# A change to a kernel

A Trainium2 kernel in raw Bass. Each change is traced through the code before it is run; then its result is given, and at the end why.

## The inputs

From the reference program:

~~~python
kernel_name = 'mk_flamingo_gated_d2_seqx_r8_9b69f9'
~~~

The reference program's inputs, by name, type and shape:

~~~text
x: float32 [32, 64, 128]
ctx_1024: float32 [32, 64, 128]
g_xattn: float32 [2]
g_ffn: float32 [2]
L0_xattn_Wq: float32 [128, 128]
L0_xattn_bq: float32 [128]
L0_xattn_Wk: float32 [128, 128]
L0_xattn_bk: float32 [128]
L0_xattn_Wv: float32 [128, 128]
L0_xattn_bv: float32 [128]
L0_xattn_Wo: float32 [128, 128]
L0_xattn_bo: float32 [128]
L0_ffn_Wr: float32 [128, 8]
L0_ffn_W1: float32 [8, 128, 512]
L0_ffn_b1: float32 [8, 512]
L0_ffn_W2: float32 [8, 512, 128]
L0_ffn_b2: float32 [8, 128]
L1_xattn_Wq: float32 [128, 128]
L1_xattn_bq: float32 [128]
L1_xattn_Wk: float32 [128, 128]
L1_xattn_bk: float32 [128]
L1_xattn_Wv: float32 [128, 128]
L1_xattn_bv: float32 [128]
L1_xattn_Wo: float32 [128, 128]
L1_xattn_bo: float32 [128]
L1_ffn_w_gate: float32 [352, 128]
L1_ffn_w_up: float32 [352, 128]
L1_ffn_w_down: float32 [128, 352]
~~~

## The kernel

This version passes the check below. Parts that the changes do not touch are left out, as marked.

~~~python
from contextlib import ExitStack
import numpy as np
import concourse.bass as bass
from concourse import mybir
F32 = mybir.dt.float32
I32 = mybir.dt.int32
ALU = mybir.AluOpType
ACT = mybir.ActivationFunctionType
AX = mybir.AxisListType.X
P = 128
B, S, D = 32, 64, 128
TILES = B * S // P
H, HD = 16, 8
E, FF, TOPK = 8, 512, 2
FC = FF // P
MLP = 352
MT = 3
BLK = 16
FINE = 2.0 ** 22
EPS = 1e-5
G4 = TILES // 4
PAIRS = TILES // 2
RPT = 2
MOE_TILES = (B * TOPK + E * (RPT - 1)) // RPT
SLOTS = RPT * MOE_TILES
NCOL = max(B, MOE_TILES)
NONE = B
WEXP = FF + FC * D + FC
DFT = 32
SPARE = RPT
ROWS = B + SPARE
RADIX = 64
FAR = 3.0e38
RPC = 4
CODES = SLOTS // RPC
CODE_MAX = RADIX ** RPC - 1
TOP4 = 4
_COLS = [
    ("ident", P), ("wk0", D), ("wk0r", D), ("wq0", D), ("wq0r", D), ("cos", S), ("sin", S), ("wv0", D),
    ("bias0", 4), ("gate", 4), ("half", TILES),
    ("wo0", 2 * D), ("bv_col", 32), ("wo_t", D), ("wr", E), ("iota_e", E), ("iota_s", SLOTS), ("spare", SLOTS), ("iota_j", MOE_TILES), ("before_b", B), ("ones", P),
    ("bcol", 1), ("before_e", E), ("upto_e", E), ("b2", D),
    ("dft", P), ("wq1", D), ("wk1", D), ("wv1", D), ("bias1", 3), ("heads", 15 * H), ("idft_p", P), ("idft_r", P),
    ("iota_t", S), ("dft_g", 2 * P), ("wo1", D), ("idft_o", P), ("bo1", D),
]
COL = {}
# ... lines 47 to 50 left out
NPAR = _n
NPAR_A = COL["wo0"][0]
class Steps:
    def __init__(self, eng, sem):
        self.eng, self.sem, self.base, self.n = eng, sem, 0, 0
    def at(self, base):
        self.base, self.n = base, 0
    def did(self, ins):
        ins.then_inc(self.sem, 1)
        self.n += 1
        return ins
    def mark(self, ins):
        self.did(ins)
        return self.base + self.n
    def after(self, count):
        self.eng.wait_ge(self.sem, count)
    def settle(self):
        self.eng.wait_ge(self.sem, self.base + self.n)
    def step(self, ins):
        self.did(ins)
        self.settle()
def build(nc, a):
    with ExitStack() as ctx:
        def sb(name, cols, dt=F32):
            return ctx.enter_context(nc.sbuf_tensor("s_" + name, [P] + list(cols), dt))
# ... lines 76 to 84 left out
        ps = ctx.enter_context(nc.psum_tensor("ps", [P, 8, 512], F32))
        def shaped(v, shape):
            if len(shape) == 1:
                return v
            names = "abcdef"[:len(shape)]
            return v.rearrange(f"p ({' '.join(names)}) -> p {' '.join(names)}", **dict(zip(names, shape)))
        def carve(start, *shape):
            return shaped(region[:, start:start + int(np.prod(shape))], shape)
        taken = [0]
        def sm(*shape):
            lo = taken[0]
            taken[0] += int(np.prod(shape))
            return shaped(small[:, lo:taken[0]], shape)
        def pc(name, parts=P):
            lo, hi = COL[name]
            return par[0:parts, lo:hi]
        def tile(v, t):
            return v[:, t, :] if isinstance(t, int) else v[:, bass.ds(t, 1), :].rearrange("p a d -> p (a d)")
        ctxT = shaped(ctxS[:, 0:B * S], (B, S))
        acc = shaped(ctxS[:], (ROWS, S))
# ... lines 105 to 122 left out
        NW = 2 * MT * P + MLP
        NB_W = NW // BLK
# ... lines 125 to 155 left out
        NH = MLP // BLK
        hmx, hsc, hin = ([sm(2 * NH) for _ in range(3)] for _ in range(3))
        assert taken[0] <= 2000, taken[0]
        names = """ld_par ld_x0 ld_x1 ld_ctx0 ld_ctx1 ld_rest ld_ctxn ld_wall ld_ffn kbd_first kbd_second kbd_done spare_zero vbd_zero vbd_half hmask_ready bias_rows bias_product bias_ready x_biased gates preloaded
        ve_ready pow_done rstd_ready xn_a xn_a_late dve_a proj rope_half rope_sum v_done v_used tr1 tr1_used
        s_done mx_done s_sub exp_done tp_done pt_done pv_done rl_done an_done at_done at_copied y_done x1_done
        xn_b xn_b_late tr2 tr2_used pool_sums pooled_ready route_mm route_in dve_r ld_ready le_ready experts_ready packed_ready acc_ready
        cf_done cf_used kv_done kv_used kv_biased
        w0 w1 w2 w3 w4 w5 xg_done h_done hg_done y2_done acc_done
        wsc_ready wabs_ready wv_ready wm_ready wq_ready wq_tr wq_used bo_scaled bo_added
        x2_tr x2_done xn_c xf_done xf_used q_done q_used pp_done hs_done hs_read hs_turned cf_ready corr_done corr_read
        dve_c lead_ready lead_exp lags_ready lags_turned gx_ready g_done of_done of_ready
        y1_done y1_ready o_done x3_done
        xn_d xv_done xm_done xd_done xq_done xqt_done xqt_used gu_done sg_done hh_done hv_done hm_done hd_done hq_done ht_done ht_used dn_done x4_done out_done dve_d""".split()
        m = {n: ctx.enter_context(nc.semaphore(n)) for n in names}
# ... lines 171 to 184 left out
        def normalise(eng, g0, g1, done, nth):
            eng.wait_ge(m["rstd_ready"], nth)
            for t in range(g0, g1):
                if eng is nc.scalar:
                    ins = eng.activation(xn[:, t, :], x[:, t, :], ACT.Identity, bias=shift[:, t:t + 1], scale=rstd[:, t:t + 1])
                else:
                    ins = eng.tensor_scalar(xn[:, t, :], x[:, t, :], rstd[:, t:t + 1], shift[:, t:t + 1], ALU.mult, ALU.add)
                ins.then_inc(done, 1)
        def powers(pool, g0, g1):
            ln["pool"] += 1
            pool.wait_ge(m["ve_ready"], 2 * ln["pool"])
            pool.tensor_tensor(rstd[:, g0:g1], ve[:, g0:g1], pc("half")[:, g0:g1], ALU.pow).then_inc(m["pow_done"], 1)
            pool.wait_ge(m["pow_done"], ln["pool"])
            pool.tensor_tensor(shift[:, g0:g1], negmean[:, g0:g1], rstd[:, g0:g1], ALU.mult).then_inc(m["rstd_ready"], 1)
        def blocks(z):
            return z.rearrange("p (n k) -> p n k", k=BLK)
        def spread(z, nblk):
            return z.unsqueeze(2).broadcast_to([P, nblk, BLK])
        def fp4_scale(eng, st, src, nblk, amax, sc, inv, v):
            st.step(eng.tensor_reduce(amax, blocks(src), AX, ALU.max, apply_absolute_value=True))
            st.step(eng.tensor_scalar(sc, amax, FINE / 6.0, FINE * 1e-12, ALU.mult, ALU.max))
            st.step(eng.reciprocal(inv, sc))
            return fp4_shrunk(eng, blocks(v), blocks(src), spread(inv, nblk))
        def fp4_shrunk(eng, out, src, inv):
            return eng.scalar_tensor_tensor(out, src, 1.0 - 2.0 ** -24, inv, ALU.mult, ALU.mult)
        def fp4_off(eng, out, mag, z):
            return eng.scalar_tensor_tensor(out, mag, 1.5, z, ALU.max, ALU.subtract)
        def fp4_round(eng, st, v, mag, diff):
            st.step(fp4_off(eng, diff, mag, v))
            return fp4_off(eng, diff, mag, diff)
        def fp4_unscale(eng, diff, sc, nblk, out):
            return eng.tensor_tensor(blocks(out), blocks(diff), spread(sc, nblk), ALU.mult)
        @block.sync
        def _(sp):
            xs = a["x"].rearrange("(t u) s d -> (u s) t d", u=2)
            sp.dma_start(par[:, 0:NPAR_A], a["par"][:, 0:NPAR_A]).then_inc(m["ld_par"], 16)
            for h in range(2):
                cols, ts = slice(B * S // 2 * h, B * S // 2 * (h + 1)), slice(TILES // 2 * h, TILES // 2 * (h + 1))
                sp.dma_start(ctxS[:, cols], a["ctxT"][:, cols]).then_inc(ctx_sem[h], 16)
                sp.dma_start(x[:, ts, :], xs[:, ts, :]).then_inc(x_sem[h], 16)
            sp.dma_start(par[:, NPAR_A:NPAR], a["par"][:, NPAR_A:NPAR]).then_inc(m["ld_rest"], 16)
            sp.dma_start(ctxN[:], a["ctx"].rearrange("(t u) s d -> (u s) t d", u=2)).then_inc(m["ld_ctxn"], 16)
            for e in range(E):
                sp.dma_start(wall[:, e, :], a["wall"][e]).then_inc(m["ld_wall"], 16)
            sp.wait_ge(m["x1_done"], TILES)
            sp.dma_start(wnat, a["ffn"]).then_inc(m["ld_ffn"], 16)
            sp.wait_ge(m["ld_wall"], 16 * E)
            sp.wait_ge(m["experts_ready"], 1)
            def feed(j):
                e = sp.value_load(experts[0:1, j:j + 1], min_val=0, max_val=E - 1)
                if j >= 6:
                    sp.wait_ge(m["y2_done"], j - 5)
                sp.dma_start(wbuf[j % 6], wall[:, bass.ds(e, 1), :].rearrange("p a w -> p (a w)")).then_inc(w_sem[j % 6], 16)
            for j in range(MOE_TILES):
                feed(j)
            out = a["out"].rearrange("(q t u) s d -> q (u s) t d", t=2, u=2)
            for q in range(PAIRS):
                sp.wait_ge(m["x4_done"], q + 1)
                sp.dma_start(out[q], x[:, 2 * q:2 * q + 2, :]).then_inc(m["out_done"], 16)
            sp.wait_ge(m["out_done"], 16 * PAIRS)
        @block.gpsimd
        def _(pool):
# ... lines 247 to 251 left out
            def bias_rows():
                pool.wait_ge(m["ld_rest"], 16)
                pool.tensor_copy(bvrep, pc("bv_col")[:, H:H + 1].broadcast_to([P, P])).then_inc(m["bias_rows"], 1)
                pool.tensor_copy(borow, pc("ident")[:, H:H + 1].broadcast_to([P, P])).then_inc(m["bias_rows"], 1)
            def head_blocks(g):
                pool.wait_ge(m["rope_sum"], g + 1)
                pool.wait_ge(m["s_done"], 4 * (g - 1))
                cols = kT[:, 8 * g:8 * g + 8, :].rearrange("p b s -> p (b s)")
                for j in range(8):
                    pool.tensor_scalar(kbd[g % 2][:, j, :], cols, hmask[:, j:j + 1], None, ALU.mult).then_inc(m["kbd_done"], 1)
            pool.wait_ge(m["hmask_ready"], 2)
            for r in range(2 * G4):
# ... lines 264 to 266 left out
                pool.wait_ge(m["rope_half"], 2 * (r + 1))
                dst = (kT if r < G4 else qT)[:, 8 * (r % G4):8 * (r % G4) + 8, :]
                pool.tensor_tensor(dst, rt[r % 2][0], rt[r % 2][1], ALU.add).then_inc(m["rope_sum"], 1)
                if r == 3:
                    bias_rows()
            def bias_added(g):
                pool.wait_ge(m["xn_a_late" if g >= 2 else "xn_a"], 4 * (g % 2) + 4)
                pool.wait_ge(m["bias_ready"], 1)
                pool.tensor_tensor(x[:, 4 * g:4 * g + 4, :], x[:, 4 * g:4 * g + 4, :],
                                   bout.unsqueeze(1).broadcast_to([P, 4, D]), ALU.add).then_inc(m["x_biased"], 1)
# ... lines 277 to 317 left out
            for g in range(G4):
                powers(pool, 4 * g, 4 * g + 4)
            for q in range(PAIRS):
                if q == 6:
                    powers(pool, 0, 4)
# ... lines 323 to 325 left out
            def x_unscale(g):
                pool.wait_ge(m["xd_done"], g + 1)
                fp4_unscale(pool, qd[g % 2], xsc[g % 2], 4 * D // BLK, qv[g % 2]).then_inc(m["xq_done"], 1)
# ... lines 329 to 332 left out
            x_unscale(1)
            for q in range(PAIRS + 1):
                g = q // 2 + 2
                if q >= 1:
# ... lines 337 to 340 left out
                    fp4_unscale(pool, hd[u], hsc[(q - 1) % 3], 2 * NH, hq[u].rearrange("p a n -> p (a n)")).then_inc(m["hq_done"], 1)
                if g < G4 and q % 2 == 1:
                    x_unscale(g)
        @block.scalar
        def _(act):
            def preload(function):
                act.activation(spare, pc("gate")[:, 0:1], function).then_inc(m["preloaded"], 1)
                preloads.append(function)
                act.wait_ge(m["preloaded"], len(preloads))
# ... lines 350 to 352 left out
            def values_kept(r):
                act.wait_ge(m["v_done"], r + 1)
                for half in range(2):
                    rows = slice(S * half, S * half + S)
                    src = ps[rows, 4 + r % 2, :].rearrange("p (b c h d) -> p b c h d", b=4, c=8, h=2)[:, :, :, half, :]
                    lo = (HD + 1) * half
                    act.copy(vbd[rows, 4 * r:4 * r + 4, :, lo:lo + HD], src).then_inc(m["v_used"], 1)
            def x_transposed(g):
                act.wait_ge(m["tr1"], g + 1)
                act.copy(xt[:, 512 * g:512 * g + 512], ps[:, 6 + g % 2, :]).then_inc(m["tr1_used"], 1)
            act.wait_ge(m["vbd_zero"], 2)
            act.wait_ge(m["vbd_half"], 2)
# ... lines 365 to 369 left out
            def second_blocks(first):
                act.wait_ge(m["hmask_ready"], 2)
                act.wait_ge(m["rope_sum"], 2)
                cols = kT[:, 8:16, :].rearrange("p b s -> p (b s)")
                for j in range(first, first + 4):
                    act.activation(kbd[1][:, j, :], cols, ACT.Identity, scale=hmask[:, j:j + 1]).then_inc(m["kbd_second"], 1)
# ... lines 376 to 383 left out
            def exponent(t):
                act.wait_ge(m["s_sub"], t + 1)
                act.activation(pr[t % 2], ssub[t % 2].rearrange("p h s -> p (h s)"), ACT.Exp, scale=scale).then_inc(m["exp_done"], 1)
            def probs_turned(t):
                for half in range(2):
                    act.wait_ge(m["tp_done"], 2 * t + (half + 1))
                    act.copy(pT[t % 2][:, 4 * half:4 * half + 4, :].rearrange("p a c -> p (a c)"),
                             ps[:, 4 + half, :]).then_inc(m["pt_done"], 1)
            def output_turned(t):
                act.wait_ge(m["at_done"], t + 1)
                act.copy(anT[t % 2], ps[:, 6 + t % 2, 2 * P:3 * P]).then_inc(m["at_copied"], 1)
# ... lines 395 to 405 left out
            def context_turned(g):
                act.wait_ge(m["cf_done"], g + 1)
                act.copy(ctxF[:, 512 * g:512 * g + 512], ps[:, 4 + g % 2, :]).then_inc(m["cf_used"], 1)
            def tokens_turned(g):
                act.wait_ge(m["tr2"], g + 1)
                act.copy(xt[:, 512 * g:512 * g + 512], ps[:, 6 + g % 2, :]).then_inc(m["tr2_used"], 1)
# ... lines 412 to 421 left out
            for g in range(2 * G4):
                act.wait_ge(m["kv_done"], g + 1)
                rows = slice(8 * (g % G4), 8 * (g % G4) + 8)
                plain, swapped = (kf, kfs) if g < G4 else (vf, vfs)
                src = ps[:, 6 + g % 2, :].rearrange("p (b c s) -> p b c s", c=2, s=DFT)
                act.copy(plain[:, rows], src)
# ... lines 428 to 430 left out
            def gelu(j):
                act.wait_ge(m["h_done"], j + 1)
                for c in range(FC):
                    ins = act.activation(hg[j % 3][:, c, :], ps[:, j % 3, RPT * S * c:RPT * S * (c + 1)], ACT.Gelu,
                                         bias=wbuf[j % 6][:, FF + FC * D + c:FF + FC * D + c + 1])
                ins.then_inc(m["hg_done"], 1)
# ... lines 437 to 442 left out
            for g in range(3):
                act.wait_ge(m["wq_tr"], g + 1)
                dst = wdT.rearrange("p c d -> p (c d)") if g == 2 else wguT[:, MT * P * g:MT * P * (g + 1)]
                act.copy(dst, ps[:, 6 + g % 2, 0:MT * P]).then_inc(m["wq_used"], 1)
            def x_turned(g):
                act.wait_ge(m["xf_done"], g + 1)
                act.copy(xf[:, 512 * g:512 * g + 512], ps[:, 2 * (g % 2), :]).then_inc(m["xf_used"], 1)
            def q_turned(g):
                act.wait_ge(m["q_done"], g + 1)
                act.copy(qf[:, 8 * g:8 * g + 8].rearrange("p b c s -> p (b c s)"), ps[:, 2 * (g % 2) + 1, :]).then_inc(m["q_used"], 1)
            def heads_turned(k):
                act.wait_ge(m["hs_done"], k + 1)
                act.copy(cfs, ps[:, 4:6, 0:P]).then_inc(m["hs_read"], 1)
                act.wait_ge(m["hs_turned"], k + 1)
                act.copy(cfT.rearrange("p a b -> p (a b)"), ps[:, 6, 0:2 * P]).then_inc(m["cf_ready"], 1)
            def exp_lead(k):
                act.wait_ge(m["lead_ready"], k + 1)
                act.activation(ec, lead, ACT.Exp).then_inc(m["lead_exp"], 1)
            def turn_gx(k):
                act.wait_ge(m["lags_turned"], k + 1)
                if k:
                    act.wait_ge(m["g_done"], 4 * k)
                act.copy(gx, ps[:, 6, 0:P].rearrange("p (t h) -> p t h", h=H).unsqueeze(3).broadcast_to([P, TILES // 2, H, HD])
                         ).then_inc(m["gx_ready"], 1)
            def y1_turned(g):
                act.wait_ge(m["y1_done"], g + 1)
                act.copy(y1.rearrange("p a b -> p (a b)"), ps[:, 2, :]).then_inc(m["y1_ready"], 1)
            normalise(act, 0, 4, m["xn_c"], 7)
            normalise(act, 4, 8, m["xn_c"], 8)
            x_turned(0)
            normalise(act, 8, 12, m["xn_c"], 9)
            x_turned(1)
            q_turned(0)
            normalise(act, 12, 16, m["xn_c"], 10)
            x_turned(2)
            q_turned(1)
            x_turned(3)
            q_turned(2)
            q_turned(3)
            preload(ACT.Exp)
            heads_turned(0)
            exp_lead(0)
            heads_turned(1)
            turn_gx(0)
            exp_lead(1)
            turn_gx(1)
            y1_turned(0)
            y1_turned(1)
            def turned_x(g):
                act.wait_ge(m["xqt_done"], g + 1)
                if g >= 2:
                    act.wait_ge(m["gu_done"], 4 * (g - 1))
                act.copy(xqT[g % 2], ps[:, 0, :]).then_inc(m["xqt_used"], 1)
            def silu(q):
                act.wait_ge(m["gu_done"], 2 * q + 2)
                act.activation(sg[q % 2], ps[:, 1:3, 0:MLP], ACT.Silu).then_inc(m["sg_done"], 1)
            def magnitude(q):
                act.wait_ge(m["hv_done"], q + 1)
                if q >= 2:
                    act.wait_ge(m["hd_done"], q - 1)
                act.activation(hm[q % 2], hh[q % 2].rearrange("p a n -> p (a n)"), ACT.Abs, scale=FINE).then_inc(m["hm_done"], 1)
            def x_magnitude(g):
                act.wait_ge(m["xv_done"], g + 1)
                if g >= 2:
                    act.wait_ge(m["xd_done"], g - 1)
                act.activation(qm[g % 2], qv[g % 2], ACT.Abs, scale=FINE).then_inc(m["xm_done"], 1)
            y1_turned(2)
            normalise(act, 0, 4, m["xn_d"], 11)
            y1_turned(3)
            normalise(act, 4, 8, m["xn_d"], 12)
            x_magnitude(0)
            preload(ACT.Silu)
            normalise(act, 8, 12, m["xn_d"], 13)
            turned_x(0)
            x_magnitude(1)
            silu(0)
            normalise(act, 12, 16, m["xn_d"], 14)
            turned_x(1)
            for q in range(PAIRS + 1):
                g = q // 2 + 2
                if q + 1 < PAIRS:
                    silu(q + 1)
                if q < PAIRS:
                    magnitude(q)
                if g < G4 and q % 2 == 0:
                    x_magnitude(g)
                if q >= 1:
                    act.wait_ge(m["ht_done"], q)
                    act.copy(hT[(q - 1) % 2].rearrange("p a k b -> p a (k b)"), ps[:, 5:7, 0:MT * P]).then_inc(m["ht_used"], 1)
                if q in (2, 4):
                    turned_x(q // 2 + 1)
        @block.vector
        def _(dve):
            st = Steps(dve, m["dve_a"])
            dve.memset(vbd[0:S, :, :, HD + 1:2 * HD + 2], 0.0).then_inc(m["vbd_zero"], 1)
            dve.memset(vbd[0:S, :, :, HD:HD + 1], 1.0).then_inc(m["vbd_zero"], 1)
            dve.wait_ge(m["ld_par"], 16)
            dve.tensor_reduce(hsum, pc("ident").rearrange("p (h d) -> p h d", d=HD), AX, ALU.add).then_inc(m["hmask_ready"], 1)
            dve.wait_ge(m["hmask_ready"], 1)
            dve.tensor_tensor(hmask, hsum[:, 0:8], hsum[:, 8:H], ALU.add).then_inc(m["hmask_ready"], 1)
            for r in range(2 * G4):
                if r == 2:
                    for h in range(2):
                        dve.wait_ge(x_sem[h], 16)
                        ln_stats(dve, st, 8 * h, 8 * h + 8)
                col = COL["bias0"][0] + (2 if r < G4 else 0)
                dve.wait_ge(m["proj"], r + 1)
                if r >= 2:
                    dve.wait_ge(m["rope_sum"], r - 1)
                for j, table in enumerate(("cos", "sin")):
                    dve.scalar_tensor_tensor(
                        rt[r % 2][j], ps[:, 2 * (r % 2) + j, :].rearrange("p (b s) -> p b s", s=S), par[:, col + j:col + j + 1],
                        pc(table).unsqueeze(1).broadcast_to([P, 8, S]), ALU.add, ALU.mult).then_inc(m["rope_half"], 1)
                if r in (2, 5):
                    dve.wait_ge(m["rope_sum"], 1)
                    dve.wait_ge(m["hmask_ready"], 2)
                    for j in range(0 if r == 2 else 4, 4 if r == 2 else 8):
                        dve.tensor_scalar(kbd[0][:, j, :], kT[:, 0:8, :].rearrange("p b s -> p (b s)"), hmask[:, j:j + 1], None,
                                          ALU.mult).then_inc(m["kbd_first"], 1)
                if r == 3:
                    normalise(dve, TILES // 2, TILES, m["xn_a_late"], 2)
            def scores(u):
                return ps[:, 2 * u:2 * u + 2, :].rearrange("p a (h k) -> p (a h) k", k=S)
            def values_out(u):
                return ps[:, 6 + u, 0:H * (HD + 1)].rearrange("p (h d) -> p h d", d=HD + 1)
            def row_max(t):
                dve.wait_ge(m["s_done"], t + 1)
                dve.tensor_reduce(mx[t % 2], scores(t % 2), AX, ALU.max).then_inc(m["mx_done"], 1)
            def subtract(t):
                dve.wait_ge(m["mx_done"], t + 1)
                if t >= 2:
                    dve.wait_ge(m["exp_done"], t - 1)
                else:
                    dve.wait_ge(m["rope_sum"], 2 * G4 - 1 + t)
                dve.tensor_tensor(ssub[t % 2], scores(t % 2), mx[t % 2].unsqueeze(2).broadcast_to([P, H, S]),
                                  ALU.subtract).then_inc(m["s_sub"], 1)
            def inverse_sums(t):
                dve.wait_ge(m["pv_done"], t + 1)
                dve.reciprocal(rl[t % 2], values_out(t % 2)[:, :, HD]).then_inc(m["rl_done"], 1)
            def divide(t):
                dve.wait_ge(m["rl_done"], t + 1)
                dve.tensor_tensor(an[t % 2].rearrange("p (h d) -> p h d", d=HD), values_out(t % 2)[:, :, 0:HD],
                                  rl[t % 2].unsqueeze(2).broadcast_to([P, H, HD]), ALU.mult).then_inc(m["an_done"], 1)
            def add_out(t):
                dve.wait_ge(m["y_done"], t + 1)
                dve.wait_ge(m["x_biased"], t // 4 + 1)
                dve.scalar_tensor_tensor(x[:, t, :], ps[:, 6 + t % 2, 3 * P:4 * P], tg[:, 0:1], x[:, t, :],
                                         ALU.mult, ALU.add).then_inc(m["x1_done"], 1)
            row_max(0)
            subtract(0)
            dve.wait_ge(m["gates"], 1)
            dve.wait_ge(m["bias_product"], 1)
            dve.tensor_scalar(bout, ps[:, 4, 0:D], tg[:, 0:1], None, ALU.mult).then_inc(m["bias_ready"], 1)
            row_max(1)
            subtract(1)
# ... lines 598 to 676 left out
            def rows_of(i):
                code = dve.value_load(packed[0:1, i:i + 1], min_val=0, max_val=CODE_MAX)
                return [((code // RADIX ** k) % RADIX).with_bounds(min_val=0, max_val=ROWS - 1) for k in range(RPC)]
            def collect(j, rows):
                dve.wait_ge(m["y2_done"], j + 1)
                if j:
                    dve.wait_ge(m["acc_done"], RPT * j)
                for k, b in enumerate(rows):
                    row = acc[:, bass.ds(b, 1), :].rearrange("p a s -> p (a s)")
                    w = wB[:, RPT * j + k:RPT * j + k + 1]
                    dve.scalar_tensor_tensor(row, ps[:, 4 + j % 2, S * k:S * k + S], w, row, ALU.mult, ALU.add).then_inc(m["acc_done"], 1)
            rows = rows_of(0)
            for i in range(CODES):
                collect(2 * i, rows[0:RPT])
                ahead = rows_of(i + 1) if i + 1 < CODES else None
                collect(2 * i + 1, rows[RPT:RPC])
                rows = ahead
                if i == 1:
                    dve.wait_ge(m["ld_ffn"], 16)
                    sr.did(dve.tensor_reduce(wmx, blocks(wnat), AX, ALU.max, apply_absolute_value=True))
                if i == 2:
                    sr.settle()
# ... lines 699 to 705 left out
            def group(z, g):
                return z[:, 4 * g:4 * g + 4, :].rearrange("p t d -> p (t d)")
            def moe_out(g):
                dve.wait_ge(m["x2_tr"], g + 1)
                dve.scalar_tensor_tensor(group(x, g), ps[:, 4 + g % 2, :], tg[:, 1:2], group(x, g),
                                         ALU.mult, ALU.add).then_inc(m["x2_done"], 1)
                dve.wait_ge(m["x2_done"], g + 1)
                ln_stats(dve, dc, 4 * g, 4 * g + 4)
            def products(g):
                rows = slice(8 * g, 8 * g + 8)
                dve.wait_ge(m["q_used"], g + 1)
                dc.step(dve.tensor_scalar(qf[:, rows, 0, 0], qf[:, rows, 0, 0], b64[:, 0:1], None, ALU.add))
                dve.wait_ge(m["kv_biased"], 2)
                for z, k in ((pp, kf), (pq, kfs)):
                    dve.tensor_tensor(z[:, rows].rearrange("p b c s -> p (b c s)"), qf[:, rows].rearrange("p b c s -> p (b c s)"),
                                      k[:, rows].rearrange("p b c s -> p (b c s)"), ALU.mult).then_inc(m["pp_done"], 1)
# ... lines 722 to 740 left out
            def roll_values(q):
                dve.wait_ge(m["kv_biased"], 4)
                dve.wait_ge(m["g_done"], q + 1)
                gps = ps[:, q % 2, :].rearrange("p (t z c) -> p t z c", t=2, z=2)
                for z, (o, v) in enumerate(((of1, vf), (of2, vfs))):
                    dve.tensor_tensor(o[:, 2 * q:2 * q + 2, :], gps[:, :, z, :],
                                      v[:, 4 * q:4 * q + 4].rearrange("p (t u) c s -> p t (u c s)", t=2), ALU.mult).then_inc(m["of_done"], 1)
            def bias_added(g):
                dve.wait_ge(m["bo_scaled"], 1)
                dve.wait_ge(m["xn_c"], 4 * g + 4)
                dve.tensor_tensor(x[:, 4 * g:4 * g + 4, :], x[:, 4 * g:4 * g + 4, :],
                                  bo1g.unsqueeze(1).broadcast_to([P, 4, D]), ALU.add).then_inc(m["bo_added"], 1)
# ... lines 753 to 764 left out
            def attention_out(g):
                dve.wait_ge(m["bo_added"], g + 1)
                dve.wait_ge(m["o_done"], g + 1)
                dve.scalar_tensor_tensor(group(x, g), ps[:, 3, :], tg[:, 2:3], group(x, g), ALU.mult, ALU.add).then_inc(m["x3_done"], 1)
            def x_stats(g):
                dve.wait_ge(m["x3_done"], g + 1)
                ln_stats(dve, dd, 4 * g, 4 * g + 4)
            def x_scale(g):
                u = g % 2
                dve.wait_ge(m["xn_d"], 4 * g + 4)
                if g >= 2:
                    dve.wait_ge(m["xqt_done"], g - 1)
                fp4_scale(dve, dd, xn[:, 4 * g:4 * g + 4, :].rearrange("p t d -> p (t d)"), 4 * D // BLK,
                          xmx[u], xsc[u], xin[u], qv[u]).then_inc(m["xv_done"], 1)
            def x_round(g):
                dve.wait_ge(m["xm_done"], g + 1)
                fp4_round(dve, dd, qv[g % 2], qm[g % 2], qd[g % 2]).then_inc(m["xd_done"], 1)
            def pair_step(q):
                u, w, n3 = q % 2, (q - 1) % 2, q % 3
                first, second = q < PAIRS, 1 <= q <= PAIRS
                if first:
                    dve.wait_ge(m["sg_done"], q + 1)
# ... lines 787 to 791 left out
                if first:
# ... lines 793 to 795 left out
                    flat = hh[u].rearrange("p a n -> p (a n)")
                    k = dd.mark(dve.tensor_reduce(hmx[n3], blocks(flat), AX, ALU.max, apply_absolute_value=True))
                if q >= 3:
                    finish(q - 3)
# ... lines 800 to 804 left out
            def finish(q):
                dve.wait_ge(m["dn_done"], q + 1)
                both = x[:, 2 * q:2 * q + 2, :].rearrange("p t d -> p (t d)")
                dve.scalar_tensor_tensor(both, ps[:, 7, 0:2 * D], tg[:, 3:4], both, ALU.mult, ALU.add).then_inc(m["x4_done"], 1)
            def out_and_stats(g):
                attention_out(g)
                x_stats(g)
            roll_values(5)
            out_and_stats(0)
            roll_values(6)
            roll_values(7)
            out_and_stats(1)
            out_and_stats(2)
            x_scale(0)
            attention_out(3)
            x_round(0)
            x_stats(3)
            x_scale(1)
            x_round(1)
            for q in range(PAIRS + 3):
                g = q // 2 + 2
                pair_step(q)
                if g < G4:
                    (x_scale if q % 2 == 0 else x_round)(g)
        @block.tensor
        def _(pe):
            mm, tr = pe.matmul, pe.transpose
            ident = pc("ident")
            pe.wait_ge(m["ld_par"], 16)
            pe.wait_ge(m["ld_ctx0"], 16)
            def project(r):
                src = ctxT if r < G4 else shaped(xt[:, 0:B * S], (B, S))
                cols = src[:, 8 * (r % G4):8 * (r % G4) + 8, :].rearrange("p b s -> p (b s)")
                if r >= 2:
                    pe.wait_ge(m["rope_half"], 2 * (r - 1))
                w = ("wk0", "wk0r") if r < G4 else ("wq0", "wq0r")
                mm(ps[:, 2 * (r % 2), :], pc(w[0]), cols, start=True, stop=True)
                mm(ps[:, 2 * (r % 2) + 1, :], pc(w[1]), cols, start=True, stop=True).then_inc(m["proj"], 1)
            def values(r):
                if r >= 2:
                    pe.wait_ge(m["v_used"], 2 * (r - 1))
                for k in range(4):
                    for half in range(2):
                        ins = mm(ps[S * half:S * half + S, 4 + r % 2, D * k:D * k + D], ctxT[:, 4 * r + k, :], pc("wv0"),
                                 start=True, stop=True)
                ins.then_inc(m["v_done"], 1)
            def turn(g, src, bank, done):
                for k in range(4):
                    ins = tr(ps[:, bank, P * k:P * k + P], src[:, 4 * g + k, :], ident)
                ins.then_inc(done, 1)
            for r in range(2):
                project(r)
                values(r)
            values(2)
            values(3)
            pe.wait_ge(m["ld_ctx1"], 16)
            project(2)
            project(3)
            values(4)
            values(5)
            for h in range(2):
                for g in (2 * h, 2 * h + 1):
                    pe.wait_ge(m["xn_a_late" if h else "xn_a"], 4 * (g % 2) + 4)
                    if g >= 2:
                        pe.wait_ge(m["tr1_used"], g - 1)
                    turn(g, xn, 6 + g % 2, m["tr1"])
                for g in (2 * h, 2 * h + 1):
                    pe.wait_ge(m["tr1_used"], g + 1)
                    project(G4 + g)
                if h == 0:
                    values(6)
                    values(7)
            def keys_queries(t):
                g = t // 4
                if g == 0:
                    pe.wait_ge(m["kbd_first"], 8)
                elif g == 1:
                    pe.wait_ge(m["kbd_second"], 8)
                else:
                    pe.wait_ge(m["kbd_done"], 8 * (g - 1))
                pe.wait_ge(m["rope_sum"], G4 + g + 1)
                if t >= 2:
                    pe.wait_ge(m["s_sub"], t - 1)
                else:
                    pe.wait_ge(m["rope_half"], 4 * G4 - 2 + 2 * t)
                for n in range(4):
                    half, row = n % 2, (n % 2 + n // 2) % 2
                    k = S * (2 * (t % 4) + row)
                    rows = slice(S * half, S * half + S)
                    ins = mm(ps[S * row:S * row + S, 2 * (t % 2) + half, :], qT[rows, 2 * t + row, :],
                             kbd[g % 2][rows, :, k:k + S], start=True, stop=True)
                ins.then_inc(m["s_done"], 1)
            def turn_probs(t):
                pe.wait_ge(m["exp_done"], t + 1)
                for half in range(2):
                    if t >= 1:
                        pe.wait_ge(m["pt_done"], 2 * t - 1 + half)
                    elif half == 0:
                        pe.wait_ge(m["bias_ready"], 1)
                    for k in range(4):
                        c = P * (4 * half + k)
                        ins = tr(ps[:, 4 + half, P * k:P * k + P], pr[t % 2][:, c:c + P], ident)
                    ins.then_inc(m["tp_done"], 1)
            def weigh_values(t):
                pe.wait_ge(m["pt_done"], 2 * t + 2)
                if t >= 2:
                    pe.wait_ge(m["x1_done"], t - 1)
                else:
                    pe.wait_ge(m["tr1_used"], G4)
                n = 2 * (HD + 1)
                for c in range(8):
                    for row in range(2):
                        ins = mm(ps[S * row:S * row + S, 6 + t % 2, n * c:n * c + n], pT[t % 2][:, c, S * row:S * row + S],
                                 vbd[:, 2 * t + row, c, :], start=True, stop=True)
                ins.then_inc(m["pv_done"], 1)
            def turn_output(t):
                pe.wait_ge(m["an_done"], t + 1)
                tr(ps[:, 6 + t % 2, 2 * P:3 * P], an[t % 2], ident).then_inc(m["at_done"], 1)
            def project_out(t):
                pe.wait_ge(m["at_copied"], t + 1)
                mm(ps[:, 6 + t % 2, 3 * P:4 * P], anT[t % 2], pc("wo_t"), start=True, stop=True).then_inc(m["y_done"], 1)
            keys_queries(0)
            pe.wait_ge(m["ld_rest"], 16)
            pe.wait_ge(m["v_used"], 4 * G4)
            pe.wait_ge(m["bias_rows"], 2)
            mm(ps[:, 4, 0:D], bvrep, pc("wo_t"), start=True, stop=False)
            mm(ps[:, 4, 0:D], borow, pc("wo0")[:, 0:D], start=False, stop=True).then_inc(m["bias_product"], 1)
            keys_queries(1)
            for t in range(TILES):
                turn_probs(t)
                if t + 2 < TILES:
                    keys_queries(t + 2)
                if t >= 1:
                    turn_output(t - 1)
                weigh_values(t)
                if t >= 1:
                    project_out(t - 1)
            turn_output(TILES - 1)
            project_out(TILES - 1)
            pe.wait_ge(m["ld_ctxn"], 16)
            def context_to_frequency(g):
                if g >= 2:
                    pe.wait_ge(m["cf_used"], g - 1)
                for k in range(4):
                    ins = mm(ps[:, 4 + g % 2, P * k:P * k + P], ctxN[:, 4 * g + k, :], pc("dft"), start=True, stop=True)
                ins.then_inc(m["cf_done"], 1)
            def turn_tokens(g):
                pe.wait_ge(m["xn_b_late" if g >= 2 else "xn_b"], 4 * (g % 2) + 4)
                if g >= 2:
                    pe.wait_ge(m["tr2_used"], g - 1)
                turn(g, xn, 6 + g % 2, m["tr2"])
            def context_kv(n):
                pe.wait_ge(m["cf_used"], G4)
                if n >= 2:
                    pe.wait_ge(m["kv_used"], n - 1)
                else:
                    pe.wait_ge(m["tr2_used"], n + 3)
                mm(ps[:, 6 + n % 2, :], pc("wk1" if n < G4 else "wv1"), ctxF[:, 512 * (n % G4):512 * (n % G4) + 512],
                   start=True, stop=True).then_inc(m["kv_done"], 1)
            def pool_tokens(first, last):
                for t in range(first, last):
                    pe.wait_ge(*((m["xn_b_late"], t - 7) if t >= 8 else (m["xn_b"], t + 1)))
                    ins = mm(ps[:, 0, 2 * t:2 * t + 2], xn[:, t, :], pc("dft")[:, 0:P:S], start=True, stop=True)
                return ins
            context_to_frequency(0)
            pool_tokens(0, 8)
            pe.wait_ge(m["x1_done"], TILES - 1)
            turn_tokens(0)
            context_to_frequency(1)
            pe.wait_ge(m["x1_done"], TILES)
            turn_tokens(1)
            pool_tokens(8, 15)
            turn_tokens(2)
            context_to_frequency(2)
            pool_tokens(15, TILES).then_inc(m["pool_sums"], 1)
            context_to_frequency(3)
            turn_tokens(3)
            pe.wait_ge(m["pooled_ready"], 1)
            mm(ps[0:B, 1, 0:E], pooled, pc("wr"), start=True, stop=True).then_inc(m["route_mm"], 1)
            context_kv(0)
            context_kv(1)
            context_kv(2)
            pe.wait_ge(m["route_in"], 1)
            mm(ps[0:E, 1, 0:NCOL], mem[0:B], pc("ones", B)[:, 0:NCOL], start=True, stop=True)
            mm(ps[0:B, 2, 0:E], pc("before_b", B), mem[0:B], start=True, stop=True)
            tr(ps[0:E, 3, 0:B], wt[0:B], pc("ident", B)[:, 0:B]).then_inc(m["route_mm"], 1)
            pe.wait_ge(m["route_in"], 2)
            mm(ps[0:B, 4, 0:E], tcol[0:E, 0:B], pc("before_e", E), start=True, stop=True)
            mm(ps[0:E, 5, 0:MOE_TILES], pc("upto_e", E), tcol[0:E, 0:MOE_TILES], start=True, stop=True).then_inc(m["route_mm"], 1)
            context_kv(3)
            pe.wait_ge(m["route_in"], 3)
            mm(ps[0:1, 3, 0:MOE_TILES], pc("ones", E)[:, 0:1], tend[0:E], start=True, stop=True).then_inc(m["route_mm"], 1)
            context_kv(4)
            pe.wait_ge(m["route_in"], 4)
            mm(ps[0:1, 0, 0:SLOTS], pc("bcol", B), ohb[0:B], start=True, stop=True)
            mm(ps[:, 1, 0:SLOTS], pc("ones", B), ohw[0:B], start=True, stop=True)
            mm(ps[:, 2, 0:B], pc("b2", E), wtT[0:E], start=True, stop=True).then_inc(m["route_mm"], 1)
            for n in range(5, 2 * G4):
                context_kv(n)
            pe.wait_ge(m["acc_ready"], 1)
            def hidden(j):
                w = wbuf[j % 6]
                pe.wait_ge(w_sem[j % 6], 16 * (j // 6 + 1))
                pe.wait_ge(m["xg_done"], RPT * (j + 1))
                if j >= 3:
                    pe.wait_ge(m["hg_done"], j - 2)
                for c in range(FC):
                    ins = mm(ps[:, j % 3, RPT * S * c:RPT * S * (c + 1)], w[:, P * c:P * c + P], xg[j % 4], start=True, stop=True)
                ins.then_inc(m["h_done"], 1)
            def second(j):
                w = wbuf[j % 6]
                pe.wait_ge(m["hg_done"], j + 1)
                if j >= 2:
                    pe.wait_ge(m["acc_done"], RPT * (j - 1))
                for c in range(FC):
                    ins = mm(ps[:, 4 + j % 2, 0:RPT * S], w[:, FF + D * c:FF + D * c + D], hg[j % 3][:, c, :],
                             start=(c == 0), stop=(c == FC - 1))
                ins.then_inc(m["y2_done"], 1)
            hidden(0)
            hidden(1)
            for j in range(MOE_TILES):
                if j + 2 < MOE_TILES:
                    hidden(j + 2)
                second(j)
            pe.wait_ge(m["wq_ready"], 1)
            for g in range(3):
                if g == 2:
                    pe.wait_ge(m["wq_used"], 1)
                for k in range(MT):
                    if g < 2:
                        ins = tr(ps[:, 6 + g % 2, P * k:P * k + P], wv[:, P * (MT * g + k):P * (MT * g + k) + P], ident)
                    else:
                        n = min(P, MLP - P * k)
                        lo = 2 * MT * P + P * k
                        ins = tr(ps[0:n, 6, P * k:P * k + P], wv[:, lo:lo + n], ident)
                ins.then_inc(m["wq_tr"], 1)
            pe.wait_ge(m["acc_done"], SLOTS)
            for g in range(G4):
                if g >= 2:
                    pe.wait_ge(m["x2_done"], g - 1)
                for k in range(4):
                    ins = tr(ps[:, 4 + g % 2, P * k:P * k + P], acc[:, 8 * g + 2 * k:8 * g + 2 * k + 2, :].rearrange("p b s -> p (b s)"), ident)
                ins.then_inc(m["x2_tr"], 1)
            def to_frequency(g):
                pe.wait_ge(m["xn_c"], 4 * g + 4)
                if g >= 2:
                    pe.wait_ge(m["xf_used"], g - 1)
                for k in range(4):
                    ins = mm(ps[:, 2 * (g % 2), P * k:P * k + P], xn[:, 4 * g + k, :], pc("dft"), start=True, stop=True)
                ins.then_inc(m["xf_done"], 1)
            def queries(g):
                pe.wait_ge(m["xf_used"], g + 1)
                if g >= 2:
                    pe.wait_ge(m["q_used"], g - 1)
                mm(ps[:, 2 * (g % 2) + 1, :], pc("wq1"), xf[:, 512 * g:512 * g + 512], start=True, stop=True).then_inc(m["q_done"], 1)
            def sum_heads(g):
                pe.wait_ge(m["pp_done"], 2 * g + 2)
                if g == 0:
                    pe.wait_ge(m["x2_done"], G4)
                if g == 2:
                    pe.wait_ge(m["hs_read"], 1)
                for k in range(4):
                    t = (4 * g + k) % 8
                    lo = COL["heads"][0] + H * (7 - t)
                    for n, z in enumerate((pp, pq)):
                        b = 2 * (4 * g + k)
                        ins = mm(ps[:, 4 + n, 0:P], par[:, lo:lo + P], z[:, b:b + 2].rearrange("p b c s -> p (b c s)"),
                                 start=(t == 0), stop=(t == 7))
                if g % 2 == 1:
                    ins.then_inc(m["hs_done"], 1)
            def correlate(h):
                pe.wait_ge(m["hs_read"], h + 1)
                pe.wait_ge(m["wq_used"], 3)
                for n in range(2):
                    ins = tr(ps[:, 6, P * n:P * n + P], cfs[:, n, :], ident)
                ins.then_inc(m["hs_turned"], 1)
                pe.wait_ge(m["cf_ready"], h + 1)
                if h:
                    pe.wait_ge(m["corr_read"], h)
                for n, w in enumerate(("idft_p", "idft_r")):
                    ins = mm(ps[:, 7, 0:P], cfT[:, n, :], pc(w), start=(n == 0), stop=(n == 1))
                ins.then_inc(m["corr_done"], 1)
            to_frequency(0)
            to_frequency(1)
            queries(0)
            to_frequency(2)
            queries(1)
            to_frequency(3)
            queries(2)
            sum_heads(0)
            queries(3)
            sum_heads(1)
            correlate(0)
            sum_heads(2)
            sum_heads(3)
            correlate(1)
            def turn_lags(h):
                pe.wait_ge(m["lags_ready"], h + 1)
                if h:
                    pe.wait_ge(m["gx_ready"], h)
                tr(ps[:, 6, 0:P], gw.rearrange("p b s -> p (b s)"), ident).then_inc(m["lags_turned"], 1)
            def spectrum(q):
                pe.wait_ge(m["gx_ready"], q // 4 + 1)
                if q >= 2:
                    pe.wait_ge(m["of_done"], 2 * (q - 1))
                for k in range(2):
                    ins = mm(ps[:, q % 2, 2 * P * k:2 * P * k + 2 * P], gx[:, (2 * q + k) % 8].rearrange("p h d -> p (h d)"),
                             pc("dft_g"), start=True, stop=True)
                ins.then_inc(m["g_done"], 1)
            def out_product(g):
                pe.wait_ge(m["of_ready"], 2 * g + 2)
                for k in range(4):
                    ins = mm(ps[:, 2, P * k:P * k + P], of1[:, 4 * g + k, :], pc("wo1"), start=True, stop=True)
                ins.then_inc(m["y1_done"], 1)
            def out_tokens(g):
                pe.wait_ge(m["y1_ready"], g + 1)
                if g:
                    pe.wait_ge(m["x3_done"], g)
                mm(ps[:, 3, :], pc("idft_o"), y1.rearrange("p a b -> p (a b)"), start=True, stop=True).then_inc(m["o_done"], 1)
            turn_lags(0)
            spectrum(0)
            spectrum(1)
            turn_lags(1)
            spectrum(2)
            spectrum(3)
            out_product(0)
            spectrum(4)
            out_tokens(0)
            spectrum(5)
            out_product(1)
            spectrum(6)
            out_tokens(1)
            spectrum(7)
            for g in range(2, G4):
                out_product(g)
                out_tokens(g)
            def turn_x(g):
                pe.wait_ge(m["xq_done"], g + 1)
                if g:
                    pe.wait_ge(m["xqt_used"], g)
                for k in range(4):
                    ins = tr(ps[:, 0, P * k:P * k + P], qv[g % 2][:, P * k:P * k + P], ident)
                ins.then_inc(m["xqt_done"], 1)
            def gate_up(t):
                pe.wait_ge(m["xqt_used"], t // 4 + 1)
                if t >= 2:
                    pe.wait_ge(m["hh_done"], t // 2)
                else:
                    pe.wait_ge(m["x3_done"], G4)
                for n in range(2):
                    ins = mm(ps[:, 1 + 2 * n + t % 2, 0:MLP], xqT[(t // 4) % 2][:, P * (t % 4):P * (t % 4) + P], wguT[:, MT * P * n:MT * P * n + MLP],
                             start=True, stop=True)
                ins.then_inc(m["gu_done"], 1)
            def turn_h(q):
                pe.wait_ge(m["hq_done"], q + 1)
                if q:
                    pe.wait_ge(m["ht_used"], q)
                for t in range(2):
                    for k in range(MT):
                        n = min(P, MLP - P * k)
                        ins = tr(ps[0:n, 5 + t, P * k:P * k + P], hq[q % 2][:, t, P * k:P * k + n], ident)
                ins.then_inc(m["ht_done"], 1)
            def down(q):
                pe.wait_ge(m["ht_used"], q + 1)
                if q:
                    pe.wait_ge(m["x4_done"], q)
                for t in range(2):
                    for k in range(MT):
                        n = min(P, MLP - P * k)
                        ins = mm(ps[:, 7, D * t:D * t + D], hT[q % 2][0:n, t, k, :], wdT[0:n, k, :], start=(k == 0), stop=(k == MT - 1))
                ins.then_inc(m["dn_done"], 1)
            turn_x(0)
            gate_up(0)
            gate_up(1)
            turn_x(1)
            for q in range(PAIRS + 2):
                if q + 1 < PAIRS:
                    gate_up(2 * q + 2)
                    gate_up(2 * q + 3)
                if q >= 2:
                    down(q - 2)
                if 1 <= q <= PAIRS:
                    turn_h(q - 1)
                if q in (2, 4):
                    turn_x(q // 2 + 1)
def _constants():
    c = {}
    f = np.float32
    c["ident"] = np.eye(P)
    inv = 1.0 / 10000.0 ** (np.arange(0, HD, 2, dtype=f) / f(HD)).astype(f)
    ang = np.arange(S, dtype=f)[None] * np.tile(np.concatenate([inv, inv]).astype(f), H)[:, None]
    sign = np.where(np.arange(P) % HD < HD // 2, -1.0, 1.0)[:, None]
    c["cos"], c["sin"] = np.cos(ang.astype(np.float64)), np.sin(ang.astype(np.float64)) * sign
    sel = np.zeros((P, P))
    for r in range(P):
        q = r % 32
        h = q // 8 if q < 16 else q - 16 if q < 18 else 0
        sel[32 * (r // 32) + 16 + h, r] = 1.0
    c["sel"] = sel
    c["iota_e"] = np.tile(np.arange(E), (P, 1))
    c["iota_s"] = np.tile(np.arange(SLOTS), (P, 1))
    c["spare"] = np.tile(np.arange(SLOTS) % RPT, (P, 1))
    c["iota_j"] = np.tile(np.arange(MOE_TILES), (P, 1))
    c["iota_t"] = np.tile(np.arange(S), (P, 1))
    c["half"] = np.full((P, TILES), -0.5)
    c["ones"] = np.ones((P, P))
    r = np.arange(P)[:, None]
    c["before_b"] = r < np.arange(B)[None]
    c["before_e"] = r < np.arange(E)[None]
    c["upto_e"] = r <= np.arange(E)[None]
    c["bcol"] = r - float(NONE)
    j, t = np.arange(DFT)[:, None], np.arange(S)[None]
    th = 2 * np.pi * ((j * t) % S) / S
    alt = (-1.0) ** np.arange(S)
    cos, sin = np.cos(th), np.sin(th)
    fwd = np.concatenate([cos, -sin])
    fwd[DFT] = alt
    back = np.concatenate([2 * cos, -2 * sin]) / S
    back[0], back[DFT] = 1.0 / S, alt / S
    ip = np.concatenate([2 * cos, 2 * cos]) / S / HD
    ip[0], ip[DFT] = 1.0 / S / HD, alt / S / HD
    ir = np.concatenate([2 * sin, -2 * sin]) / S / HD
    ir[0] = ir[DFT] = 0.0
    g1 = np.concatenate([cos, cos])
    g1[DFT] = alt
    g2 = np.concatenate([-sin, sin])
    g2[0] = g2[DFT] = 0.0
    two = np.eye(2)
    c["dft"] = np.kron(two, fwd.T)
    c["idft_p"], c["idft_r"], c["idft_o"] = np.kron(two, ip), np.kron(two, ir), np.kron(two, back)
    c["dft_g"] = np.concatenate([np.kron(two, g1.T), np.kron(two, g2.T)], axis=1)
    heads = np.zeros((P, 15 * H))
    heads[np.arange(P), 7 * H + np.arange(P) // HD] = 1.0
    c["heads"] = heads
    return {k: np.asarray(v, f) for k, v in c.items()}
def kernel(**inputs):
    import concourse.bacc as bacc
    from concourse.bass_utils import run_bass_kernel_spmd as run
    z = {k: np.ascontiguousarray(v) for k, v in inputs.items()}
    partner = np.arange(D) ^ (HD // 2)
    cols = _constants()
    for n, k in (("wq0", "Wq"), ("wk0", "Wk"), ("wv0", "Wv")):
        cols[n] = z["L0_xattn_" + k].T
    cols["wq0r"], cols["wk0r"] = cols["wq0"][:, partner], cols["wk0"][:, partner]
    bq, bk = z["L0_xattn_bq"], z["L0_xattn_bk"]
    cols["bias0"] = np.stack([bq, bq[partner], bk, bk[partner]], axis=1)
    cols["bv_col"] = np.zeros((P, 32), np.float32)
    cols["bv_col"][:, 16] = z["L0_xattn_bv"]
    cols["wo_t"] = z["L0_xattn_Wo"].T
    cols["gate"] = np.tile(np.stack([z["g_xattn"], z["g_ffn"]], axis=1).reshape(1, 4), (P, 1))
# ... lines 1255 to 1265 left out
    cols["bo1"] = np.tile(z["L1_xattn_bo"], (P, 1))
# ... lines 1267 to 1284 left out
    a = {k: nc.dram_tensor(k, v.shape, mybir.dt.from_np(v.dtype), kind="ExternalInput").ap() for k, v in arrays.items()}
    a["out"] = nc.dram_tensor("out", (B, S, D), F32, kind="ExternalOutput").ap()
# ... lines 1287 to 1290 left out
~~~

## The check

Each version is built for the chip and then run in the instruction-level simulator with its race detector on. The run must end, and the outputs must be finite and agree with the reference within bounds. A version can fail by a data race, a semaphore race, a deadlock, NaN or inf, wrong values, a read of memory that it has not written, or a refusal by the build. The simulator fills memory that was never written with NaN and refuses most reads of bytes that still belong to an earlier tile.

## Change 1, to the kernel above

~~~diff
--- before.py
+++ after.py
@@ -522,7 +522,7 @@
                 g = q // 2 + 2
                 if q + 1 < PAIRS:
                     silu(q + 1)
-                if q < PAIRS:
+                if q not in (2, 4) and q < PAIRS:
                     magnitude(q)
                 if g < G4 and q % 2 == 0:
                     x_magnitude(g)
@@ -531,6 +531,7 @@
                     act.copy(hT[(q - 1) % 2].rearrange("p a k b -> p a (k b)"), ps[:, 5:7, 0:MT * P]).then_inc(m["ht_used"], 1)
                 if q in (2, 4):
                     turned_x(q // 2 + 1)
+                    magnitude(q)
         @block.vector
         def _(dve):
             st = Steps(dve, m["dve_a"])
@@ -874,6 +875,9 @@
                 if h == 0:
                     values(6)
                     values(7)
+            def keep_clock(n, bank):
+                for _ in range(n):
+                    mm(ps[:, bank, 3 * P:4 * P], ident, pc("dft"), start=True, stop=True)
             def keys_queries(t):
                 g = t // 4
                 if g == 0:
@@ -930,6 +934,7 @@
             mm(ps[:, 4, 0:D], bvrep, pc("wo_t"), start=True, stop=False)
             mm(ps[:, 4, 0:D], borow, pc("wo0")[:, 0:D], start=False, stop=True).then_inc(m["bias_product"], 1)
             keys_queries(1)
+            keep_clock(6, 5)
             for t in range(TILES):
                 turn_probs(t)
                 if t + 2 < TILES:
@@ -1041,15 +1046,16 @@
             pe.wait_ge(m["acc_done"], SLOTS)
             for g in range(G4):
                 if g >= 2:
+                    keep_clock(1 if g == 2 else 5, 3)
                     pe.wait_ge(m["x2_done"], g - 1)
                 for k in range(4):
                     ins = tr(ps[:, 4 + g % 2, P * k:P * k + P], acc[:, 8 * g + 2 * k:8 * g + 2 * k + 2, :].rearrange("p b s -> p (b s)"), ident)
                 ins.then_inc(m["x2_tr"], 1)
             def to_frequency(g):
-                pe.wait_ge(m["xn_c"], 4 * g + 4)
                 if g >= 2:
                     pe.wait_ge(m["xf_used"], g - 1)
                 for k in range(4):
+                    pe.wait_ge(m["xn_c"], 4 * g + k + 1)
                     ins = mm(ps[:, 2 * (g % 2), P * k:P * k + P], xn[:, 4 * g + k, :], pc("dft"), start=True, stop=True)
                 ins.then_inc(m["xf_done"], 1)
             def queries(g):
@@ -1084,6 +1090,7 @@
                 for n, w in enumerate(("idft_p", "idft_r")):
                     ins = mm(ps[:, 7, 0:P], cfT[:, n, :], pc(w), start=(n == 0), stop=(n == 1))
                 ins.then_inc(m["corr_done"], 1)
+            keep_clock(5, 3)
             to_frequency(0)
             to_frequency(1)
             queries(0)
@@ -1173,7 +1180,9 @@
                         n = min(P, MLP - P * k)
                         ins = mm(ps[:, 7, D * t:D * t + D], hT[q % 2][0:n, t, k, :], wdT[0:n, k, :], start=(k == 0), stop=(k == MT - 1))
                 ins.then_inc(m["dn_done"], 1)
+            keep_clock(16, 4)
             turn_x(0)
+            keep_clock(2, 4)
             gate_up(0)
             gate_up(1)
             turn_x(1)
@@ -1185,6 +1194,10 @@
                     down(q - 2)
                 if 1 <= q <= PAIRS:
                     turn_h(q - 1)
+                if q < 2:
+                    keep_clock(6 - q, 7)
+                if PAIRS - 2 <= q <= PAIRS:
+                    keep_clock(9 if q == PAIRS - 2 else 3, 0)
                 if q in (2, 4):
                     turn_x(q // 2 + 1)
 def _constants():
~~~

### Trace

1. The diff, in order.
   - ACT pair loop: `magnitude(q)` for q=2 and q=4 moves behind the `hT` copy and `turned_x`; touches `hm`, `hh`, `hm_done`.
   - PE: new `keep_clock(n, bank)`, n matmuls of `ident` by `pc("dft")` into columns 384:512 of a bank.
   - `keep_clock(6, 5)` after `keys_queries(1)`.
   - `keep_clock(1 or 5, 3)` in the x2 loop at g=2, 3.
   - `to_frequency`: the `xn_c` wait becomes one per tile, behind the `xf_used` wait.
   - `keep_clock(5, 3)` before `to_frequency(0)`.
   - `keep_clock(16, 4)` and `(2, 4)` around `turn_x(0)`.
   - `keep_clock(6 - q, 7)` at q=0, 1; `keep_clock(9 or 3, 0)` at q=6, 7, 8.

2. Does moving `magnitude(2)` create a cycle? ACT at q=2 now runs `silu(3)`, `x_magnitude(3)`, wait `ht_done`>=2, hT copy, `turned_x(2)`, `magnitude(2)`.
   - `silu(3)` needs `gu_done`>=8, so PE `gate_up(6)` and `(7)`, which need `hh_done`>=3 from DVE `pair_step(2)`. Its printed first part waits `sg_done`>=3, given by `silu(2)` at ACT q=1.
   - `x_magnitude(3)` needs `xv_done`>=4, from `x_scale(3)` after `pair_step(2)`. That waits `xqt_done`>=2, long since met.
   - `ht_done`>=2 is PE `turn_h(1)`, needing `hq_done`>=2, so Pool for pair 1, so the rounding of pair 1 in the second part of `pair_step(2)`. That part uses `w = (q - 1) % 2`, hence magnitude 1, not 2. The exact waits in `pair_step` are left out.
   - `turned_x(2)` needs `xqt_done`>=3: PE `turn_x(2)` needs `xq_done`>=3, Pool `x_unscale(2)` at its q=1, needing `xd_done`>=3 from `x_round(2)` at DVE q=1, needing `xm_done`>=3 from ACT q=0.
   None of these needs `hm_done`=3. The chain ends in earlier trips, so no cycle at q=2.

3. The same at q=4. `silu(5)` needs `gate_up(10)` and `(11)`: `xqt_used`>=3 (ACT q=2) and `hh_done`>=5 (`pair_step(4)`, using `sg_done` 5 from ACT q=3). `finish(1)` inside `pair_step(4)` needs `dn_done`>=2, PE q=3. `ht_done`>=4 needs hq of pair 3. `turned_x(3)` needs `xq_done`>=4: Pool `x_unscale(3)` at q=3, from `x_round(3)` at DVE q=3, which stands after `pair_step(3)` and hence after magnitude 2. Magnitude 2 was issued at the end of ACT q=2 and needed only what step 2 lists. `magnitude(4)` then waits `hv_done`>=5 and `hd_done`>=3. No part of it awaits PE q=5, where `gate_up(12)` needs `xqt_used`>=4. This closes as well.

4. Does the later magnitude lose a data order? Issue order of the magnitudes stays 0,1,2,3,4, so each `hm_done` count still names the same pair. DVE overwrites `hh[0]` for pair 4 only after `pair_step(3)`, which rounds pair 2 and so consumes `hm[0]`. `magnitude` keeps its own `hv_done` and `hd_done` waits. Could a consumer have used `ht_used` as a proxy for magnitude 2? The printed `ht_used` waiters are `turn_h` and `down`, which touch banks 5, 6, 7, `hq` and `hT`, not `hm`. No order is lost in the printed lines.

5. Operands of `keep_clock`. `ident` is [128,128], `pc("dft")` [128,128], both fp32 in SBUF; the output is 128 fp32 columns, within one bank. "dft" lies past `NPAR_A`, so it arrives with `ld_rest`. The first call follows `pe.wait_ge(m["ld_rest"], 16)` on the same queue, so it is loaded. `start=True` clears the written-bits over the whole bank by the Trainium skill's PSUM page, so each call must not split an open group in its bank; that is checked below per bank.

6. Bank 5, `keep_clock(6, 5)`. Last users: `values(r)` for odd r, read by ACT `values_kept`. Two `v_used` per r over 8 rounds give 16, and PE waited `4 * G4` = 16. DVE may still be reading bank 4 for `bout` and banks 0 to 3 for scores: other banks. Next writer is `turn_probs(0)` half 1, on PE, and the tensor page states that matmuls complete in program order. Clear.

7. Bank 3 in the x2 loop. Hidden uses banks 0 to 2, second uses 4 and 5, the weight transposes 6 and 7. Earlier bank 3 users are routing results; PE waited `route_in`>=4, `acc_ready`, and `acc_done`>=SLOTS, which DVE signals after routing. DVE `moe_out` reads 4 and 5 meanwhile. At g=2 the call writes bank 3 while DVE is in bank 4: different banks. The call before `to_frequency(0)` is the same situation. `queries(1)` is the next bank 3 writer, with its own start, and ACT reads only after `q_done`. Clear.

8. `to_frequency`. Only ACT `normalise` calls in the print increment `xn_c`, in tile order 0..15, one each. Tile 4g+k waits 4g+k+1: g=0 gives 1,2,3,4; g=2 gives 9..12; g=3 ends at 16. ScalarE is strict FIFO, so a count names its tile. Does starting bank 0 at `xn_c`>=1 expose an old reader? Gelu on banks 0 to 2 is covered by `hg_done` up to MOE_TILES in `second`; for g=2 bank 0 is covered by `xf_used`>=1, g=3 bank 2 by `xf_used`>=2. Deadlock from the swap: ACT turns x(0) after tiles 4..7, needing only `xf_done`>=1, then normalises 8..11. It advances.

9. Bank 4, `keep_clock(16, 4)`. Last readers: `moe_out`, covered by `x2_done`>=G4 in `sum_heads(0)`; ACT `heads_turned` of banks 4 and 5, covered by `hs_read`>=2 in `correlate(1)`. Sum groups closed at t=7. Spectrum uses 0 and 1, out_product 2, out_tokens 3. `attention_out(3)` may still read bank 3, a different bank. The second call also precedes `gate_up(1)`, first writer of bank 4 columns 0:352 with `start=True`. Clear.

10. Bank 7 at q=0, 1. The last earlier reader is DVE on the correlation. `turn_lags(1)` waits `lags_ready`>=2 (best_lags left out), but `gate_up(0)` waits `x3_done`>=G4, and DVE signals that after its correlation work. `down(0)` comes at q=2, so no `finish` read is live and no group is open. Counts are 6 and 5 matmuls. Clear.

11. Bank 0 at q=6, 7, 8. Its last writer is `turn_x(3)` at q=4, read by ACT `turned_x(3)`, giving `xqt_used`=4. PE passed `gate_up(12)` at q=5, with 12//4+1 = 4, before q=6. Nothing later reads bank 0; `roll_values(6)` is covered by `x3_done`. The extra matmuls carry no increment, so no count shifts.

12. Weighing. No printed place shows a fault. The riskiest new access is `keep_clock` in bank 0 against ACT's `turned_x(3)` read, closed by `pe.wait_ge(m["xqt_used"], t // 4 + 1)` at t=12. The riskiest reorder is `magnitude(4)` behind `turned_x(3)`, whose chain ends in DVE trip 3. Some doubt stays with the unprinted lines of `pair_step`. The forecast is a pass.

Verdict before the run: it passes the check (chance of passing: 90 in 100).

### Result

The version passed the check. It also gave the right result on a Trainium2 chip.

## Why change 1 passed

A near version failed with a data race:

~~~text
PsumBankConflict: PSUM bank conflict (core 0): PE WRITE(ps) and the earlier Activation READ(ps) both use PSUM bank 7, partitions 0-31, and nothing orders them: the earlier instruction is Activation instruction #290 and engine PE is only synchronized with Activation instructions through #289.
Prior Instruction I-2220 : ACT TensorCopy wait:S[wq_tr]>=2 out=[dt.float32@s_region_set+24704:[[28480, 128], [1, 384]]] in=[dt.float32@ps_set+3584:[[4096, 128], [1, 384]]]  update:S[wq_used]++1
[cut]
~~~

From that version to this one (the hunks that bear on the fault; 6 others are left out):

~~~diff
--- before.py
+++ after.py
@@ -875,7 +876,7 @@
                     values(6)
                     values(7)
-            def keep_clock(n):
+            def keep_clock(n, bank):
                 for _ in range(n):
-                    mm(ps[:, 7, 3 * P:4 * P], ident, pc("dft"), start=True, stop=True)
+                    mm(ps[:, bank, 3 * P:4 * P], ident, pc("dft"), start=True, stop=True)
             def keys_queries(t):
                 g = t // 4
@@ -1047,5 +1047,5 @@
             for g in range(G4):
                 if g >= 2:
-                    keep_clock(1 if g == 2 else 5)
+                    keep_clock(1 if g == 2 else 5, 3)
                     pe.wait_ge(m["x2_done"], g - 1)
                 for k in range(4):
~~~

The easiest place to break is the filler matmul in the x2 loop. It runs between the weight transposes and `pe.wait_ge(m["x2_done"], g - 1)`. At that point PE has waited only for `wq_used`>=1, asked at g == 2 of the transpose loop. ACT may therefore still be copying the g = 1 transposes out of bank 7.

The near version's `keep_clock` wrote `ps[:, 7, 3 * P:4 * P]`. Its message names the ACT copy with `wait:S[wq_tr]>=2`, source `ps_set+3584` (7 x 512, bank 7), and says PE is synchronized only through #289. #290 is that g = 1 copy and #289 likely the g = 0 copy. The PE write is likely `keep_clock(1)` at g == 2, since the message does not name it.

The columns were disjoint, 384:512 against 0:384. The PSUM skill page says two engines collide by bank and 32-partition quadrant, whatever the columns, and the message applies this.

`keep_clock(1 if g == 2 else 5, 3)` uses bank 3, while the weight copies read 6 and 7 and `moe_out` reads 4 and 5. The last printed PE writes to bank 3 before it are routing products, issued before PE's wait for `route_in`>=4; their readers are not printed. Before the change, the next PE write to bank 7 came in `correlate`, after `pe.wait_ge(m["wq_used"], 3)`.

The trace in hindsight. The forecast was right. Step 7 decided it: it gives the weight transposes banks 6 and 7 and finds bank 3 free. It never says that the g = 1 copy is unwaited there, and step 12 ranks bank 0 as riskiest instead.

Loose: step 2, "The chain ends in earlier trips", holds for ACT's trips only; `silu(3)` needs `hh_done`>=3 from `pair_step(2)`, the same trip number on DVE, which in turn needs `silu(2)` from ACT q=1.

False: step 12, "whose chain ends in DVE trip 3"; PE issues `turn_x(3)` after `turn_h(3)`, which waits `hq_done`>=4, for pair 3, rounded in DVE trip 4. Neither makes a cycle.

Steps 2 to 4 rested on left-out lines of `pair_step`, and steps 7 and 10 on unprinted readers. The pass settles those doubts for this version.

To carry over. When filler matmuls are added on PE, find for each call the last reader of its whole PSUM bank on another engine and the wait that PE has already passed for it. Disjoint columns do not help.
